# A change to a kernel

A Trainium2 kernel in raw Bass. Each change is traced through the code before it is run; then its result is given, and at the end why.

## The inputs

From the reference program:

~~~python
kernel_name = 'mk_gnn_resnorm_d1_gnn_r8_4d5555'
~~~

The reference program's inputs, by name, type and shape:

~~~text
x: float32 [12500, 128]
src: int32 [200000]
dst: int32 [200000]
edge_type_9: int32 [200000]
L0_gnn_W_msg: float32 [128, 128]
L0_gnn_b_msg: float32 [128]
L0_gnn_edge_embed: float32 [9, 128]
L0_gnn_W_ih: float32 [384, 128]
L0_gnn_W_hh: float32 [384, 128]
L0_gnn_b_ih: float32 [384]
L0_gnn_b_hh: float32 [384]
~~~

## The kernel

This version passes the check below. Parts that the changes do not touch are left out, as marked.

~~~python
import math
import concourse.bass as bass
from concourse import mybir
from contextlib import ExitStack
N, H, E, NT = 12500, 128, 200000, 9
P = 128
G = 4
TILES = 1564
ND = 3328
BN = 256
FB = 128
RUN = 16
NQ = ND // FB
CB0 = ND // BN
MOST = 4
HI = 98
HC = NT + HI
TAIL = N - (HI - 1) * P
SPREAD = math.sqrt(E * math.sqrt(ND / N) * (1 - math.sqrt(ND / N)))
T0 = int((E * math.sqrt(ND / N) - 4.5 * SPREAD) // (G * P)) * G
TC = int((E * math.sqrt(ND / N) + 4.5 * SPREAD) // P) + 2
NG = TILES - T0
GROUPS = NG // G
EP = TILES * P
W = 96
NB = 3
RING = 17
OB = 4
KB = 3 * OB
ROUNDS = TILES // RING
GP = 256
R = 4 * BN
NBLK = (N + BN - 1) // BN
ACC = N + 100
DUMP = N
TW = (G - 1) * NT + P + 1
EPS = 1e-5
MARGIN = 100.0
PARTS = 49
XU = 4
UNITS = -(-HI // XU)
PRE = UNITS + 2
LEAD = 4
REST = 4
AHEAD = 3
SWITCH = 22
FIRST = 4
STEPS = (3, 4)
SHIFT = 3
TURN_AT = (15, 18)
XS = 3 * HI * H // 2
BW = HC * FB // 2
F32 = mybir.dt.float32
BF16 = mybir.dt.bfloat16
F16 = mybir.dt.float16
I32 = mybir.dt.int32
U16 = mybir.dt.uint16
ALU = mybir.AluOpType
ACT = mybir.ActivationFunctionType
AX = mybir.AxisListType.X
ET = mybir.EngineType
def place(rank):
    return N * (rank / E) ** 2
def width(g):
    r = min(E, T0 * P + 512 * (g + 1))
    nodes = 512 * 2.0 * N * r / (E * E)
    return min(W, 4 * math.ceil((nodes + 7.0 * math.sqrt(512.0) * nodes / 512 + 4) / 4))
def tiles_for(n, m):
    mean = E * (math.sqrt((n + m) / N) - math.sqrt(n / N))
    return math.ceil((mean + 5.5 * math.sqrt(mean) + 1) / P)
def windows_of(run):
    out, n = [], run * RUN
    while n < (run + 1) * RUN:
        m = max([1] + [k for k in range(2, MOST + 1) if n % RUN + k <= RUN and tiles_for(n, k) == 1])
        out.append((n, m, tiles_for(n, m)))
        n += m
    return out
def even_blocks():
    work = {r: sum(t for _, _, t in windows_of(r)) for r in range(ND // RUN)}
    blocks = [[] for _ in range(NQ)]
    for r in sorted(work, key=lambda r: -work[r]):
        room = [b for b in blocks if len(b) < FB // RUN]
        min(room, key=lambda b: sum(work[k] for k in b)).append(r)
    blocks.sort(key=lambda b: sum(work[k] for k in b))
    return [r for b in blocks[:1] + blocks[:0:-1] for r in b]
RUNS = even_blocks()
NODES = [r * RUN + k for r in RUNS for k in range(RUN)]
PLACE = {n: i for i, n in enumerate(NODES)}
DS = [(n, m, k, tiles) for r in RUNS for n, m, tiles in windows_of(r) for k in range(tiles)]
SLOTS_N = len(DS)
J = -(-SLOTS_N // P)
PIECES = [(0, 4), (4, 8), (8, J)]
TURNS = [(a, min(a + 4, J)) for a in range(0, J, 4)]
BANKS = ND // MOST
def pieces(e):
    n, m, _, _ = DS[e]
    out, d = [], 0
    while d < m:
        b, held = divmod(PLACE[n] + d, MOST)
        w = min(m - d, MOST - held)
        out.append((b, held, d, w))
        d += w
    return out
BANK_LAST = {b: e for e in range(SLOTS_N) for b, _, _, _ in pieces(e)}
def slot_table():
    thr = [float(n) for n, _, _, _ in DS] + [0.0] * (J * P - SLOTS_N)
    off = [float(P * k) for _, _, k, _ in DS] + [0.0] * (J * P - SLOTS_N)
    end = [float(n + m) if k == t - 1 else -1.0 for n, m, k, t in DS] + [-1.0] * (J * P - SLOTS_N)
    keys = [n * HC for n in thr]
    return [[t[j * P + p] for t in (thr, off, end, keys) for j in range(J)] for p in range(P)]
STAGES = ("hh", "ms", "ih", "rz", "t2", "th", "yt", "turn", "bn", "sd", "ln")
SLOTS = (("hh", "ms"), ("ih", "rz"), ("t2", "th", "zero"), ("yt",), (), (), (), ("turn",), ("bn",), ("sd", "ln"))
# ... lines 113 to 132 left out
    def pick(g, top):
        if first and added >= 2 * (first[0] + 1):
            return first.pop(0)
        if main and (g >= GROUPS or top - MARGIN >= BN * (main[0] + 1)):
            return main.pop(0)
        return None
# ... lines 139 to 191 left out
ITEMS, LB, UB, LATE = schedule()
WG = [width(g) for g in range(GROUPS)]
ORDER = [it[2] for it in ITEMS if it[0] == "hh"]
POS = {b: i for i, b in enumerate(ORDER)}
STORES = [BN // RUN if b < CB0 else 1 for b in ORDER]
def stored(i):
    return 16 * sum(STORES[:i + 1])
def updates_before():
    n, start, out = 0, 0, {}
    for it in ITEMS:
        if it[0] in ("G", "end"):
            start = n
        if it[0] == "hh":
            out[("sums", it[1])] = start
        out[it] = n
        if it[0] == "wrap":
            start = n + 2
        n += {"GA": 1, "zero": 1, "wrap": 2}.get(it[0], 0)
    return out
BEFORE = updates_before()
def wing(i, slow):
    return 0 if slow or i < LATE else (i - LATE + 1) % 2
def before(i, slow):
    j = i - 1
    while j >= 0 and wing(j, slow) != wing(i, slow):
        j -= 1
    return j + 1
def loaded(i, slow):
    return sum(wing(j, slow) == wing(i, slow) for j in range(i + 1))
def gnn_kernel(nc, x, xT, srcT, dstT, typT, dstG, dstC, dstS, dstB, rec, srcA, typA, dstE, low, table,
               wmT, bmsg, emb, wihT, whhT, bih, bhh, out):
    ctx = ExitStack()
    with ctx:
        def sb(name, shape, dt=F32):
            return ctx.enter_context(nc.sbuf_tensor(name, shape, dt))
        def pb(name, shape):
            return ctx.enter_context(nc.psum_tensor(name, shape, F32))
        def sem(name):
            return ctx.enter_context(nc.semaphore(name))
# ... lines 231 to 233 left out
        bw = [mem[:, XS + 2 * (R + W) + k * BW:XS + 2 * (R + W) + (k + 1) * BW] for k in range(2)]
        Bb = [b.bitcast(F16).rearrange("p (h d) -> p h d", h=HC) for b in bw]
        whole = mem[:, 0:2 * ACC].rearrange("p (a n) -> p a n", a=2)
        recI = bw[1][:, 0:J * 3 * P].bitcast(I32).rearrange("p (j e c) -> p j e c", j=J, c=3)
        slow_idx = bw[1][:, 0:TILES].bitcast(I32)
        slow_tI = bw[1][:, TILES:2 * TILES].bitcast(I32)
        slow_typ = bw[1][:, 2 * TILES:2 * TILES + TILES // 2].bitcast(F16)
        at = [0]
        def early(n):
            at[0] += n
            assert at[0] <= BW
            return bw[0][:, at[0] - n:at[0]]
        pre = bw[0][:, 0:2 * J * P].bitcast(F16).rearrange("p (c j e) -> p c j e", c=4, j=J)
        gI = early(2 * G * P).bitcast(I32).rearrange("p (j e) -> p j e", j=2)
        coarseI = early(TC).bitcast(I32)
        dstI = early(NG).bitcast(I32)
        early(max(0, 2 * J * P - at[0]))
        hiI = bw[0][:, at[0]:at[0] + J * P].bitcast(I32).rearrange("p (j e) -> p j e", j=J)
        typI = early(NG).bitcast(I32)
        sortI = early(TILES + 1).bitcast(I32)
        gm = early(2 * GP).rearrange("p (a g) -> p a g", a=2)
        idx = sb("idx", [P, NG], I32)
        rel = sb("rel", [P, GROUPS, G], F16)
        typ = sb("typ", [P, NG], F16)
        prm = sb("prm", [P, 2, J * P, 2], F16)
        lo, key = (prm[:, c, :, :] for c in range(2))
        dtyp = sb("dtyp", [P, J * P], F16)
        words = prm[:, :, :, :].rearrange("p c n t -> p (c n t)").bitcast(F32)
        fineI = words[:, 0:J * P].bitcast(I32).rearrange("p (j e) -> p j e", j=J)
        one = sb("one", [P, 1])
        gbI = sb("gbI", [1, GROUPS], I32)
        vi = sb("vi", [1, 8])
        flag = sb("flag", [1, 1], I32)
        iota = sb("iota", [P, MOST * HC], F16)
        ident = sb("ident", [P, P])
        nid = sb("nid", [P, P], BF16)
        pid = sb("pid", [P, P], BF16)
        xg = sb("xg", [P, RING, 3 * H], BF16)
        ohs = sb("ohs", [P, AHEAD, G * W])
        lbF = ohs[0:1, :, :].rearrange("p a w -> p (a w)")[:, 0:3 * GROUPS]
        tohb = sb("tohb", [P, AHEAD, TW], BF16)
        ohk = sb("ohk", [P, KB, MOST * HC], BF16)
        junk = ohk[:, :, :].rearrange("p k n -> p (k n)")
        chk = junk[0:1, 0:6 * GROUPS].bitcast(F32)
        ohl = sb("ohl", [P, KB, P], BF16)
        head = ohl[:, :, :].rearrange("p k n -> p (k n)").bitcast(F32)
        tab = head[:, 0:4 * J]
        thr, off, end, keys = (tab[:, k * J:(k + 1) * J] for k in range(4))
        cnt1, cnt2, blkI, recP = (head[:, k * J:(k + 1) * J] for k in range(4, 8))
        blkI, recP = blkI.bitcast(I32), recP.bitcast(I32)
        badc = head[:, 8 * J:9 * J + 1]
        bmb = head[0:NT, 2 * H:3 * H]
        sel = sb("sel", [P, NT - 1 + P], BF16)
        tohs = sb("tohs", [P, NT])
        spare = sb("spare", [P, 1])
        mm = sb("mm", [P, 2, 2])
        wm = sb("wm", [P, H])
        em = sb("em", [NT, H])
        wih = sb("wih", [P, 3 * H])
        whh = sb("whh", [P, 3 * H])
        bi = sb("bi", [P, 3])
        bh = sb("bh", [P, 3])
        bs = sb("bs", [P, 2])
        eps = sb("eps", [P, 1])
        xb = sb("xb", [P, BN])
        xbs = [xb[:, :], mem[:, 5 * BN:6 * BN]]
        arena = sb("arena", [P, 8 * BN])
        x1 = arena[:, :].rearrange("p (c n) -> p c n", c=4)
        temps = [arena[:, 0:5 * BN], mem[:, 0:5 * BN]]
        rzs = [a[:, 0:2 * BN].rearrange("p (a n) -> p a n", a=2) for a in temps]
        tns = [a[:, 2 * BN:4 * BN].rearrange("p (a n) -> p a n", a=2) for a in temps]
        yTs = [a[:, 4 * BN:5 * BN] for a in temps]
        yo = arena[:, 5 * BN:6 * BN].rearrange("p (s h) -> p s h", s=2)
        den = arena[:, 6 * BN:8 * BN].rearrange("p (a n) -> p a n", a=2)
        st = sb("st", [P, 2, 6])
        mv = sb("mv", [P, 2, 2])
        rs = sb("rs", [P, 2])
        sd = sb("sd", [P, 2])
        x_d = nc.dram_tensor("x_split", (N, 3 * H), BF16, kind="Internal").ap()
        g_d = nc.dram_tensor("g_scratch", (2 * GP,), F32, kind="Internal").ap()
        psb = pb("psb", [P, NB, 512])
        psf = pb("psf", [P, 2, 512])
        psg = pb("psg", [P, 512])
        pA = pb("pA", [P, 512])
        pB = pb("pB", [P, 512])
        xbank = [pA[:, :], pB[:, :], psf[:, 0, :], psf[:, 1, :]]
        banks = [(pA[:, :], pB[:, :]), (psb[:, 0, :], psb[:, 1, :])]
        g2 = psg[:, 0:2 * W].rearrange("p (a w) -> p a w", a=2)
        g2s = psg[:, 0:2 * P].rearrange("p (a w) -> p a w", a=2)
        names = ("s_idx s_gl s_dt s_tl s_lb s_w s_io s_id s_d s_mg s_sg s_bg s_fl s_tab s_dc s_so "
                 "s_blk s_ptr s_z s_bad s_sum s_prm s_tm s_te s_cp s_si s_st "
                 "s_used s_oh s_grp s_acc s_ok s_kd s_eb s_fd s_toh s_tr s_sl s_main "
                 "s_pm s_ms s_hh s_pg s_rz s_t2 s_n s_y s_pt s_mv s_sd s_ln s_xc s_p1 s_xe s_p2 s_xl s_xw s_nid s_o").split()
        S = {n: sem(n) for n in names}
        s_g = [sem(f"s_g{i}") for i in range(RING)]
        s_xd = [sem(f"s_xd{i}") for i in range(4)]
        s_fine = [sem(f"s_fine{i}") for i in range(len(PIECES))]
        s_rec = [sem(f"s_rec{i}") for i in range(len(PIECES))]
        s_x = [sem(f"s_x{i}") for i in range(2)]
        def xg32(slot):
            return xg[:, slot, 0:2 * H].bitcast(F32)
        def onehots(g):
            w = WG[g]
            f = ohs[:, g % AHEAD, 0:G * w]
            halves = f.bitcast(BF16).rearrange("p (g w k) -> p g w k", g=G, k=2)
            return f.rearrange("p (g w) -> p g w", g=G), halves[:, :, :, 1]
        def unit(u):
            return u * XU, min((u + 1) * XU, HI)
        def size(b):
            n = min(BN, N - b * BN)
            return b * BN, n, n // 2
        def read_flag(engine):
            return nc.values_load(flag[0:1, 0:1], engines=[engine], min_val=0, max_val=100,
                                  skip_runtime_bounds_check_because="a count of violated conditions")
        def store(sp, i):
            n0, n, q = size(ORDER[i])
            sp.wait_ge(S["s_ln"], i + 1)
            if ORDER[i] < CB0:
                for k in range(BN // RUN):
                    n, p = NODES[n0 + k * RUN], k * RUN // 2
                    sp.dma_start(out[n:n + RUN, :].rearrange("(p s) h -> p (s h)", s=2),
                                 yo[p:p + RUN // 2, :, :].rearrange("p s h -> p (s h)")).then_inc(S["s_o"], 16)
            else:
                sp.dma_start(out[n0:n0 + n, :].rearrange("(p s) h -> p (s h)", s=2),
                             yo[0:q, :, :].rearrange("p s h -> p (s h)")).then_inc(S["s_o"], 16)
        block = ctx.enter_context(nc.Block())
        @block.sync
        def _(sp):
            sp.dma_start(coarseI, dstC.partition_broadcast(P)).then_inc(S["s_dc"], 16)
            def load_x(u):
                if u >= 4:
                    sp.wait_ge(S["s_p1"], u - 3)
                h0, h1 = unit(u)
                full = min(h1, HI - 1)
                sp.dma_start(x1[:, u % 4, 0:(full - h0) * H].rearrange("p (h f) -> p h f", f=H),
                             x[h0 * P:full * P, :].rearrange("(h p) f -> p h f", p=P)).then_inc(s_xd[u % 4], 16)
                if full < h1:
                    sp.dma_start(x1[0:TAIL, u % 4, (full - h0) * H:(h1 - h0) * H],
                                 x[full * P:N, :]).then_inc(s_xd[u % 4], 16)
            load_x(0)
            load_x(1)
            sp.dma_start(gI[:, :, :], dstG).then_inc(S["s_gl"], 16)
            load_x(2)
            load_x(3)
            sp.dma_start(typI, typT).then_inc(S["s_tl"], 16)
            sp.dma_start(sortI, dstS).then_inc(S["s_so"], 16)
            sp.dma_start(dstI, dstT).then_inc(S["s_dt"], 16)
            sp.dma_start(lbF, low).then_inc(S["s_lb"], 16)
            for u in range(4, UNITS):
                load_x(u)
            sp.wait_ge(S["s_fl"], 1)
            bad = read_flag(ET.SP)
            def split_out(u):
                h0, h1 = unit(u)
                full = min(h1, HI - 1)
                sp.wait_ge(S["s_xl"], u + 1)
                sp.dma_start(x_d[h0 * P:full * P, :].rearrange("(h p) f -> p h f", p=P),
                             xs[:, h0:full, :, :].rearrange("p h c f -> p h (c f)")).then_inc(S["s_xw"], 16)
                if full < h1:
                    sp.dma_start(x_d[full * P:N, :],
                                 xs[0:TAIL, full, :, :].rearrange("p c f -> p (c f)")).then_inc(S["s_xw"], 16)
            def finish(slow):
                for i, b in enumerate(ORDER):
                    n0, n, q = size(b)
                    w = wing(i, slow)
                    if before(i, slow):
                        sp.wait_ge(S["s_y"], before(i, slow))
                    elif w:
                        sp.wait_ge(S["s_fd"], NQ)
                    sp.dma_start(xbs[w][:, 0:n], xT[:, n0:n0 + n]).then_inc(s_x[w], 16)
                    if i:
                        store(sp, i - 1)
                store(sp, NBLK - 1)
                sp.wait_ge(S["s_o"], stored(NBLK - 1))
            with sp.If(bad == 0):
                for u in range(UNITS):
                    split_out(u)
                finish(False)
            with sp.Else():
                finish(True)
        @block.gpsimd
        def _(pool):
            pool.iota(iota[:, :], [[1, MOST * HC]], base=0, channel_multiplier=0,
                      allow_small_or_imprecise_dtypes=True).then_inc(S["s_io"], 1)
            pool.memset(ident[:, :], 0.0).then_inc(S["s_id"], 1)
            pool.wait_ge(S["s_id"], 1)
            pool.affine_select(out=ident[:, :], in_=ident[:, :], compare_op=ALU.not_equal, fill=1.0,
                               base=0, pattern=[[-1, P]], channel_multiplier=1).then_inc(S["s_id"], 1)
            pool.memset(ring[:, :, :], 0.0).then_inc(S["s_z"], 1)
            pool.memset(tohb[:, :, :], 0.0).then_inc(S["s_z"], 1)
            pool.memset(sel[:, :], 0.0).then_inc(S["s_z"], 1)
            pool.wait_ge(S["s_z"], 3)
            pool.memset(sel[:, NT - 1:NT], 1.0).then_inc(S["s_z"], 1)
            pool.wait_ge(S["s_idx"], 16)
            def gather(p, split, idx=idx):
                if p >= RING:
                    pool.wait_ge(S["s_used"], p - RING + 1)
                pool.indirect_dma_start(
                    out=xg[:, p % RING, :] if split else xg32(p % RING), out_offset=None, in_=x_d if split else x,
                    in_offset=bass.IndirectOffsetOnAxis(ap=idx[:, p:p + 1], axis=0),
                ).then_inc(s_g[p % RING], 16)
            for p in range(FIRST):
                gather(p, False)
            for k, (j0, j1) in enumerate(PIECES):
                pool.wait_ge(S["s_blk"], k + 1)
                for j in range(j0, j1):
                    pool.indirect_dma_start(out=fineI[:, j, :], out_offset=None, in_=dstB,
                                            in_offset=bass.IndirectOffsetOnAxis(ap=blkI[:, j:j + 1], axis=0)
                                            ).then_inc(s_fine[k], 16)
            for k, (j0, j1) in enumerate(PIECES):
                pool.wait_ge(S["s_ptr"], k + 1)
                for j in range(j0, j1):
                    pool.indirect_dma_start(out=recI[:, j, :, :].rearrange("p e c -> p (e c)"), out_offset=None,
                                            in_=rec, in_offset=bass.IndirectOffsetOnAxis(ap=recP[:, j:j + 1], axis=1)
                                            ).then_inc(s_rec[k], 16)
            for p in range(FIRST, SWITCH * G):
                gather(p, False)
            pool.wait_ge(S["s_fl"], 1)
            bad = read_flag(ET.Pool)
            with pool.If(bad == 0):
                pool.wait_ge(S["s_xw"], 16 * (UNITS + 1))
                for p in range(SWITCH * G, NG):
                    gather(p, True)
            with pool.Else():
                pool.wait_ge(S["s_si"], 16)
                for p in range(SWITCH * G, TILES):
                    gather(p, False, slow_idx)
        @block.vector
        def _(v):
            cnt = [0]
            def link(ins):
                cnt[0] += 1
                ins.then_inc(S["s_d"], 1)
                v.wait_ge(S["s_d"], cnt[0])
            def more(ins):
                cnt[0] += 1
                ins.then_inc(S["s_d"], 1)
            def settle():
                v.wait_ge(S["s_d"], cnt[0])
            v.wait_ge(S["s_id"], 2)
            v.tensor_scalar(pid[:, :], ident[:, :], 1.0, None, ALU.mult)
            v.tensor_scalar(nid[:, :], ident[:, :], -1.0, None, ALU.mult).then_inc(S["s_nid"], 1)
            more(v.memset(one[:, :], 1.0))
            more(v.memset(eps[:, :], EPS))
            more(v.memset(psg[:, :], 0.0))
            v.wait_ge(S["s_dc"], 16)
            v.wait_ge(S["s_tab"], 16)
            settle()
            for j0, j1 in PIECES:
                for j in range(j0, j1):
                    more(v.tensor_scalar(junk[:, 0:TC], coarseI, thr[:, j:j + 1], None, ALU.is_lt, ALU.add,
                                         accum_out=cnt1[:, j:j + 1]))
                    settle()
                link(v.tensor_scalar(cnt1[:, j0:j1], cnt1[:, j0:j1], 1.0, 0.0, ALU.subtract, ALU.max))
                v.tensor_copy(blkI[:, j0:j1], cnt1[:, j0:j1]).then_inc(S["s_blk"], 1)
            def pointers(k):
                j0, j1 = PIECES[k]
                v.wait_ge(s_fine[k], 16 * (j1 - j0))
                for j in range(j0, j1):
                    more(v.tensor_scalar(junk[:, 0:P], fineI[:, j, :], thr[:, j:j + 1], None, ALU.is_lt, ALU.add,
                                         accum_out=cnt2[:, j:j + 1]))
                    settle()
                c1, c2 = cnt1[:, j0:j1], cnt2[:, j0:j1]
                link(v.scalar_tensor_tensor(out=c2, in0=c1, scalar=float(P), in1=c2, op0=ALU.mult, op1=ALU.add))
                link(v.tensor_tensor(c2, c2, off[:, j0:j1], ALU.add))
                v.tensor_scalar(recP[:, j0:j1], c2, 3.0, None, ALU.mult).then_inc(S["s_ptr"], 1)
            def dense_keys(k):
                j0, j1 = PIECES[k]
                srcs, dsts, typs = (recI[:, j0:j1, :, c] for c in range(3))
                high = hiI[:, j0:j1, :]
                low7, key0, kind0, base = (pre[:, c, j0:j1, :] for c in range(4))
                more(v.tensor_scalar(high, srcs, 7, None, ALU.arith_shift_right))
                more(v.scalar_tensor_tensor(out=base, in0=dsts, scalar=float(HC),
                                            in1=keys[:, j0:j1].unsqueeze(2).to_broadcast([P, j1 - j0, P]),
                                            op0=ALU.mult, op1=ALU.subtract))
                more(v.tensor_scalar(kind0, typs, 0.0, float(NT - 1), ALU.max, ALU.min))
                settle()
                more(v.scalar_tensor_tensor(out=low7, in0=high, scalar=float(-P), in1=srcs, op0=ALU.mult, op1=ALU.add))
                more(v.tensor_scalar(base, base, float(HC * (MOST + 1)), float(NT), ALU.min, ALU.add))
                settle()
                more(v.tensor_tensor(key0, base, high, ALU.add))
                v.tensor_tensor(kind0, kind0, base, ALU.add).then_inc(S["s_prm"], 1)
            pointers(0)
            v.wait_ge(S["s_gl"], 16)
            v.tensor_reduce(mm[:, 0, :], gI, AX, ALU.min)
            v.tensor_reduce(mm[:, 1, :], gI, AX, ALU.max).then_inc(S["s_mg"], 1)
            pointers(1)
            v.wait_ge(S["s_tl"], 16)
            more(v.tensor_scalar(typ[:, :], typI, 0.0, float(NT - 1), ALU.max, ALU.min))
            v.wait_ge(S["s_so"], 16)
            more(v.scalar_tensor_tensor(out=junk[:, 0:TILES], in0=sortI[:, 0:TILES], scalar=0.0,
                                        in1=sortI[:, 1:TILES + 1], op0=ALU.add, op1=ALU.is_gt,
                                        accum_out=badc[:, J:J + 1]))
            more(v.tensor_scalar(vi[:, 1:2], coarseI[0:1, T0:T0 + 1], float(ND), None, ALU.is_ge))
            more(v.tensor_scalar(vi[:, 2:3], coarseI[0:1, TC - 1:TC], float(ND), None, ALU.is_lt))
            settle()
            pointers(2)
            v.wait_ge(S["s_dt"], 16)
            v.wait_ge(S["s_bg"], 16)
            link(v.tensor_scalar(gm[:, 0, 0:GROUPS], gm[:, 0, 0:GROUPS], float(ND), None, ALU.max))
            link(v.tensor_tensor(rel[:, :, :], dstI.rearrange("p (g t) -> p g t", t=G),
                                 gm[:, 0, 0:GROUPS].unsqueeze(2).to_broadcast([P, GROUPS, G]), ALU.subtract))
            v.wait_ge(s_rec[0], 16 * (PIECES[0][1] - PIECES[0][0]))
            dense_keys(0)
            v.wait_ge(S["s_lb"], 16)
            g0 = gm[0:1, 0, 0:GROUPS]
            def part(t, k, n):
                return t[:, k * GROUPS:k * GROUPS + n]
            more(v.tensor_tensor(part(chk, 0, GROUPS), gm[0:1, 1, 0:GROUPS], g0, ALU.subtract))
            more(v.tensor_tensor(part(chk, 1, GROUPS), part(lbF, 0, GROUPS), g0, ALU.is_gt))
            more(v.tensor_tensor(part(chk, 2, GROUPS), part(lbF, 1, GROUPS), g0, ALU.is_lt))
            settle()
            link(v.tensor_tensor(part(chk, 0, GROUPS), part(chk, 0, GROUPS), part(lbF, 2, GROUPS), ALU.is_ge))
            link(v.tensor_reduce(vi[:, 0:1], chk, AX, ALU.add))
            v.wait_ge(s_rec[1], 16 * (PIECES[1][1] - PIECES[1][0]))
            dense_keys(1)
            over = chk[:, 0:GROUPS]
            fold = 1 << ((N - ND) // R).bit_length() - 1
            while fold:
                link(v.tensor_scalar(over, g0, float(ND + fold * R), float(fold * R), ALU.is_ge, ALU.mult))
                link(v.tensor_tensor(g0, g0, over, ALU.subtract))
                fold //= 2
            more(v.tensor_scalar(gbI[:, :], g0, float(ND), None, ALU.subtract))
            v.wait_ge(S["s_w"], 16 * 7)
            more(v.tensor_tensor(em[:, :], em[:, :], bmb, ALU.add))
            link(v.tensor_tensor(bs[:, :], bi[:, 0:2], bh[:, 0:2], ALU.add))
            link(v.tensor_scalar(bs[:, 1:2], bs[:, 1:2], -1.0, None, ALU.mult))
            v.wait_ge(s_rec[2], 16 * (PIECES[2][1] - PIECES[2][0]))
            v.tensor_tensor(badc[:, 0:J], recI[:, :, P - 1, 1], end, ALU.is_lt).then_inc(S["s_bad"], 1)
            v.wait_ge(S["s_sum"], 1)
            link(v.tensor_reduce(vi[:, 3:4], psg[0:1, 2 * P:2 * P + J + 1], AX, ALU.add))
            link(v.tensor_reduce(vi[:, 4:5], vi[:, 0:4], AX, ALU.add))
            v.tensor_scalar(flag[:, :], vi[:, 4:5], 100.0, None, ALU.min).then_inc(S["s_fl"], 1)
            dense_keys(2)
            v.wait_ge(S["s_io"], 1)
            v.wait_ge(S["s_z"], 4)
            v.wait_ge(S["s_fl"], 1)
            bad = read_flag(ET.DVE)
            def final(kind, i, b, slow, seen):
                n0, n, q = size(b)
                k = wing(i, slow)
                pA, pB = banks[k]
                r = rzs[k][:, :, 0:n]
                yT = yTs[k]
                o = (n0 - ND) % R
                t = tns[k][:, :, 0:n]
                xx = xbs[k][:, 0:n]
                if kind == "t2":
                    v.wait_ge(S["s_rz"], 2 * i + 2)
                    v.wait_ge(S["s_pg"], i + 1)
                    link(v.scalar_tensor_tensor(out=t[:, 0, :], in0=pB[:, 0:n], scalar=bh[:, 2:3],
                                                in1=r[:, 0, :], op0=ALU.add, op1=ALU.mult))
                    v.tensor_tensor(t[:, 1, :], t[:, 0, :], pB[:, BN:BN + n], ALU.add).then_inc(S["s_t2"], 1)
                elif kind == "yt":
                    v.wait_ge(S["s_n"], i + 1)
                    link(v.tensor_tensor(t[:, 0, :], xx, t[:, 1, :], ALU.subtract))
                    link(v.tensor_tensor(t[:, 0, :], t[:, 0, :], r[:, 1, :], ALU.mult))
                    v.wait_ge(S["s_pg"], i + 1)
                    v.scalar_tensor_tensor(out=yT[:, 0:n], in0=xx, scalar=2.0, in1=t[:, 0, :],
                                           op0=ALU.mult, op1=ALU.subtract).then_inc(S["s_y"], 1)
                elif kind == "bn":
                    v.wait_ge(S["s_pt"], i + 1)
                    for s in range(2):
                        more(v.bn_stats(st[0:q, s, :], pA[0:q, s * H:(s + 1) * H]))
                    for s in range(2):
                        v.wait_ge(S["s_d"], cnt[0] - 1 + s)
                        ins = v.bn_aggr(mv[0:q, s, :], st[0:q, s, :])
                    ins.then_inc(S["s_mv"], 1)
                elif kind == "ln":
                    v.wait_ge(S["s_sd"], i + 1)
                    if i:
                        v.wait_ge(S["s_o"], stored(i - 1))
                    link(v.reciprocal(rs[0:q, :], sd[0:q, :]))
                    for s in range(2):
                        ins = v.tensor_scalar(yo[0:q, s, :], pA[0:q, s * H:(s + 1) * H],
                                              mv[0:q, s, 0:1], rs[0:q, s:s + 1], ALU.subtract, ALU.mult)
                    ins.then_inc(S["s_ln"], 1)
                    v.wait_ge(S["s_ln"], i + 1)
                elif kind == "zero":
                    v.wait_ge(S["s_pm"], i + 1)
                    v.wait_ge(S["s_acc"], seen)
                    v.memset(ring[:, :, o:o + n], 0.0).then_inc(S["s_acc"], 1)
            linked = cnt[0]
            with v.If(bad == 0):
                settle()
                regs = {}
                def prepare(it):
                    if it[0] == "G":
                        g = it[1]
                        b, w = g % AHEAD, WG[g]
                        if g >= AHEAD:
                            v.wait_ge(S["s_grp"], g - AHEAD + 1)
                        v.tensor_tensor(onehots(g)[0], rel[:, g, :].unsqueeze(2).to_broadcast([P, G, w]),
                                        iota[:, 0:w].unsqueeze(1).to_broadcast([P, G, w]), ALU.is_equal)
                        v.tensor_tensor(tohb[:, b, 0:G * NT].rearrange("p (g t) -> p g t", t=NT),
                                        typ[:, g * G:g * G + G].unsqueeze(2).to_broadcast([P, G, NT]),
                                        iota[:, 0:NT].unsqueeze(1).to_broadcast([P, G, NT]),
                                        ALU.is_equal).then_inc(S["s_oh"], 1)
                    elif it[0] == "B":
                        a = it[1]
                        group = range(a, min(a + OB, SLOTS_N))
                        if a % (4 * P) == 0:
                            v.wait_ge(S["s_te"], 3 * (a // (4 * P) + 1))
                        if a >= KB:
                            v.wait_ge(S["s_kd"], a - KB + len(group))
                        k, m = len(group), max(DS[e][1] for e in group)
                        def pairs(oh, value, w):
                            w = -(-w // 2)
                            return v.tensor_tensor(
                                oh[:, a % KB:a % KB + k, 0:2 * w].rearrange("p k (c t) -> p k c t", t=2),
                                iota[:, 0:2 * w].rearrange("p (c t) -> p c t", t=2).unsqueeze(1)
                                .to_broadcast([P, k, w, 2]),
                                value[:, a:a + k, :].unsqueeze(2).to_broadcast([P, k, w, 2]), ALU.is_equal)
                        more(pairs(ohk, key, m * HC))
                        pairs(ohl, lo, P)
                        kinds = ohk[:, a % KB:a % KB + k, 0:m * HC].rearrange("p k (d c) -> p k d c", c=HC)
                        settle()
                        v.tensor_tensor(kinds[:, :, :, 0:NT],
# ... lines 652 to 654 left out
                def load_bases(table, at, k, hi):
                    _, vals = nc.values_load_multi_w_load_instructions(
                        table[0:1, at:at + k], engines=[ET.DVE], min_val=0, max_val=hi,
                        skip_runtime_bounds_check_because="the least destination of a group is a node")
                    return vals
# ... lines 660 to 679 left out
                ahead = {None: [("G", 0)]}
                for kind, back in (("G", AHEAD - 1), ("B", KB // OB - 1)):
                    own = [it for it in ITEMS if it[0] == kind and (kind == "G" or it[1] % OB == 0)]
                    for a, it in enumerate(own):
                        if it != ("G", 0):
# ... lines 685 to 692 left out
            with v.Else():
# ... lines 694 to 718 left out
                for i, b in enumerate(ORDER):
                    for s in STAGES:
                        final(s, i, b, True, 0)
        @block.tensor
        def _(pe):
            def split(t):
                if t < UNITS:
# ... lines 726 to 728 left out
                    if t >= 4:
                        pe.wait_ge(S["s_xl"], t - 3)
                    pe.matmul(xbank[t % 4][:, 0:m], ident[:, :], x1[:, t % 4, 0:m], start=True, stop=True,
                              skip_group_check=True)
                    pe.wait_ge(S["s_xc"], t + 1)
                    pe.matmul(xbank[t % 4][:, 0:m], nid[:, :], xs[:, h0:h1, 0, :], start=False,
                              stop=True, skip_group_check=True).then_inc(S["s_p1"], 1)
                if 1 <= t <= UNITS:
                    h0, h1 = unit(t - 1)
                    m = (h1 - h0) * H
                    pe.wait_ge(S["s_xe"], t)
                    pe.matmul(xbank[(t - 1) % 4][:, 0:m], nid[:, :], xs[:, h0:h1, 1, :], start=False,
                              stop=True, skip_group_check=True).then_inc(S["s_p2"], 1)
            pe.wait_ge(S["s_id"], 2)
            pe.wait_ge(S["s_nid"], 1)
            def turn(a):
                j0, j1 = TURNS[a]
                pe.wait_ge(S["s_prm"], min(a, len(PIECES) - 1) + 1)
                for c in range(3):
                    i = 3 * a + c
                    if i >= NB:
                        pe.wait_ge(S["s_te"], i - NB + 1)
                    for j in range(j0, j1):
                        ins = pe.matmul(psb[:, i % NB, (j - j0) * P:(j - j0 + 1) * P], pre[:, c, j, :], pid[:, :],
                                        start=True, stop=True, skip_group_check=True)
                    ins.then_inc(S["s_tm"], 1)
            for t in range(PRE):
                split(t)
                if t in TURN_AT:
                    turn(TURN_AT.index(t))
            pe.wait_ge(S["s_bad"], 1)
            pe.matmul(psg[0:1, 2 * P:2 * P + J + 1], one[:, :], badc, start=True, stop=True,
                      skip_group_check=True).then_inc(S["s_sum"], 1)
            for a in range(len(TURN_AT), len(TURNS)):
                turn(a)
            pe.wait_ge(S["s_fl"], 1)
            bad = read_flag(ET.PE)
            def final(kind, i, b, slow, seen):
                n0, n, q = size(b)
                w = wing(i, slow)
                xx = xbs[w][:, 0:n]
                p = before(i, slow)
                pA, pB = banks[w]
                yT = yTs[w]
                if kind == "hh":
                    if slow:
                        pe.wait_ge(S["s_main"], 1)
                    elif b < CB0:
                        pe.wait_ge(S["s_cp"], 2 * b + 2)
                    else:
                        pe.wait_ge(S["s_acc"], seen)
                    o = (n0 - ND) % R
                    sums = den[:, :, 0:n] if b < CB0 else ring[:, :, o:o + n]
                    if slow:
                        sums = whole[:, :, n0:n0 + n]
                    if p:
                        pe.wait_ge(S["s_t2"], p)
                    if i == 0 and not slow:
                        pe.wait_ge(S["s_xl"], UNITS)
                    if w and p == 0:
                        pe.wait_ge(S["s_eb"], BANKS)
                    pe.wait_ge(s_x[w], 16 * loaded(i, slow))
                    pe.matmul(pB[:, 0:n], whh[:, 2 * H:3 * H], xx, start=True, stop=True, skip_group_check=True)
                    parts = [(0, n, sums)]
                    if slow and b < CB0:
                        parts = [(k, RUN, whole[:, :, NODES[n0 + k]:NODES[n0 + k] + RUN]) for k in range(0, n, RUN)]
                    for k, m, sums in parts:
                        pe.matmul(pB[:, BN + k:BN + k + m], wm[:, :], sums[:, 0, :], start=False, stop=False,
                                  skip_group_check=True)
                        ins = pe.matmul(pB[:, BN + k:BN + k + m], em[:, :], sums[0:NT, 1, :], start=False, stop=True,
                                        skip_group_check=True)
                    ins.then_inc(S["s_pm"], 1)
                    if p:
                        pe.wait_ge(S["s_ln"], p)
                    for k in range(2):
                        pe.matmul(pA[:, k * BN:k * BN + n], whh[:, k * H:(k + 1) * H], xx, start=(k == 0),
                                  stop=False, skip_group_check=True)
                elif kind == "ih":
                    pe.wait_ge(S["s_ms"], i + 1)
                    for k, (bank, o) in enumerate(((pA, 0), (pA, BN), (pB, BN))):
                        ins = pe.matmul(bank[:, o:o + n], wih[:, k * H:(k + 1) * H], yT[:, 0:n], start=(k == 2),
                                        stop=True, skip_group_check=True)
                    ins.then_inc(S["s_pg"], 1)
                elif kind == "turn":
                    pe.wait_ge(S["s_y"], i + 1)
                    yv = yT[:, 0:n].rearrange("f (p s) -> f s p", s=2)
                    for s in range(2):
                        ins = pe.transpose(pA[0:q, s * H:(s + 1) * H], yv[:, s, :], ident[:, :])
                    ins.then_inc(S["s_pt"], 1)
            with pe.If(bad == 0):
                pe.wait_ge(S["s_id"], 2)
                for it in ITEMS:
                    if it[0] == "G":
                        g = it[1]
                        w = WG[g]
                        oh, oh16 = onehots(g)
                        pe.wait_ge(S["s_oh"], g + 1)
                        if g:
                            pe.wait_ge(S["s_acc"], BEFORE[("GA", g - 1)] + 1)
                        for j in range(G):
                            p = g * G + j
                            pe.wait_ge(s_g[p % RING], 16 * (p // RING + 1))
                            if g < SWITCH:
                                ins = pe.matmul(g2[:, 0, 0:w], xg32(p % RING), oh[:, j, :], start=(j == 0),
                                                stop=(j == G - 1), skip_group_check=True)
                            else:
                                for c in range(3):
                                    ins = pe.matmul(g2[:, 0, 0:w], xg[:, p % RING, c * H:(c + 1) * H], oh16[:, j, :],
                                                    start=(j == 0 and c == 0), stop=(j == G - 1 and c == 2),
                                                    skip_group_check=True)
                            ins.then_inc(S["s_used"], 1)
                        for j in range(G):
                            ins = pe.matmul(g2[:, 1, 0:w], tohb[:, g % AHEAD, j * NT:j * NT + P], oh16[:, j, :], start=False,
                                            stop=(j == G - 1), skip_group_check=True)
                        ins.then_inc(S["s_grp"], 1)
                    elif it[0] == "B":
                        e = it[1]
                        _, _, k, tiles = DS[e]
                        if e == 0:
                            pe.wait_ge(S["s_te"], 3 * len(TURNS))
                        if e % OB == 0:
                            pe.wait_ge(S["s_ok"], e // OB + 1)
                        for bank, held, d, m in pieces(e):
                            if bank >= NB and held == 0 and k == 0:
                                pe.wait_ge(S["s_eb"], bank - NB + 1)
                            ins = pe.matmul(psb[:, bank % NB, held * HC:(held + m) * HC], ohl[:, e % KB, :],
                                            ohk[:, e % KB, d * HC:(d + m) * HC], start=(k == 0), stop=(k == tiles - 1),
                                            skip_group_check=True)
                        ins.then_inc(S["s_kd"], 1)
                    elif it[0] == "F":
                        _, q, f = it
                        if f == 0:
                            pe.wait_ge(S["s_eb"], (q + 1) * FB // MOST)
                            if q == 0:
                                pe.wait_ge(S["s_xl"], UNITS)
                            elif q >= 2:
                                pe.wait_ge(S["s_cp"], q - 1)
                        for h in range(HI * f // PARTS, HI * (f + 1) // PARTS):
                            kk = P if h < HI - 1 else TAIL
                            for c in range(3):
                                ins = pe.matmul(psf[:, q % 2, 0:FB], xs[0:kk, h, c, :], Bb[q % 2][0:kk, NT + h, :],
                                                start=(h == 0 and c == 0), stop=(h == HI - 1 and c == 2),
                                                skip_group_check=True)
                        if f == PARTS - 1:
                            for t in range(NT):
                                ins = pe.matmul(psf[:, q % 2, FB:2 * FB], sel[:, NT - 1 - t:NT - 1 - t + P], Bb[q % 2][:, t, :], start=False,
                                                stop=(t == NT - 1), skip_group_check=True)
                            ins.then_inc(S["s_fd"], 1)
                    elif it[0] in STAGES:
                        final(*it, False, BEFORE[("sums", it[1])] if it[0] == "hh" else 0)
            with pe.Else():
                pe.wait_ge(S["s_id"], 2)
                pe.drain().then_inc(S["s_tr"], 1)
                with pe.Fori(0, ROUNDS) as i:
                    for s in range(RING):
                        t = i * RING + s
# ... lines 885 to 889 left out
                for i, b in enumerate(ORDER):
                    for s in STAGES:
                        final(s, i, b, True, 0)
        @block.scalar
        def _(act):
            act.dma_start(idx[:, :], srcT).then_inc(S["s_idx"], 16)
            act.dma_start(tab, table).then_inc(S["s_tab"], 16)
            act.dma_start(wm[:, :], wmT).then_inc(S["s_w"], 16)
            act.dma_start(em[:, :], emb).then_inc(S["s_w"], 16)
            act.dma_start(bmb, bmsg.partition_broadcast(NT)).then_inc(S["s_w"], 16)
            act.dma_start(wih[:, :], wihT).then_inc(S["s_w"], 16)
            act.dma_start(whh[:, :], whhT).then_inc(S["s_w"], 16)
            act.dma_start(bi[:, :], bih).then_inc(S["s_w"], 16)
            act.dma_start(bh[:, :], bhh).then_inc(S["s_w"], 16)
            def split(t):
                if t < UNITS:
                    h0, h1 = unit(t)
                    act.wait_ge(s_xd[t % 4], 16 * (t // 4 + 1) + (16 if h1 == HI else 0))
                    act.copy(xs[:, h0:h1, 0, :], x1[:, t % 4, 0:(h1 - h0) * H].rearrange("p (h f) -> p h f", f=H)
                             ).then_inc(S["s_xc"], 1)
                for back, c, done, ready in ((1, 1, "s_xe", "s_p1"), (2, 2, "s_xl", "s_p2")):
                    if back <= t < UNITS + back:
                        h0, h1 = unit(t - back)
                        act.wait_ge(S[ready], t - back + 1)
                        act.copy(xs[:, h0:h1, c, :], xbank[(t - back) % 4][:, 0:(h1 - h0) * H]
                                 .rearrange("p (h f) -> p h f", f=H)).then_inc(S[done], 1)
            def turned(a):
                j0, j1 = TURNS[a]
                cols, n = slice(j0 * P, j1 * P), (j1 - j0) * P
                for c in range(3):
                    i = 3 * a + c
                    act.wait_ge(S["s_tm"], i + 1)
                    if c < 2:
                        act.copy(prm[:, c, cols, :], psb[:, i % NB, 0:n].unsqueeze(2).to_broadcast([P, n, 2])
                                 ).then_inc(S["s_te"], 1)
                    else:
                        act.copy(dtyp[:, cols], psb[:, i % NB, 0:n]).then_inc(S["s_te"], 1)
# ... lines 927 to 940 left out
            def final(kind, i, b, slow):
                n0, n, q = size(b)
                w = wing(i, slow)
                p = before(i, slow)
                pA, pB = banks[w]
                rz, tn, msg = rzs[w], tns[w], yTs[w]
                if kind == "ms":
# ... lines 948 to 953 left out
                elif kind == "rz":
# ... lines 955 to 957 left out
                    for k in range(2):
                        act.activation(rz[:, k, 0:n], pA[:, k * BN:k * BN + n], ACT.Sigmoid,
                                       bias=bs[:, k:k + 1], scale=1.0 if k == 0 else -1.0).then_inc(S["s_rz"], 1)
                elif kind == "th":
# ... lines 962 to 992 left out
            with act.Else():
                act.dma_start(slow_idx, srcA).then_inc(S["s_si"], 16)
                act.dma_start(slow_tI, typA).then_inc(S["s_st"], 16)
                for i, b in enumerate(ORDER):
                    for s in STAGES:
                        final(s, i, b, True)
def kernel(x, src, dst, edge_type_9, L0_gnn_W_msg, L0_gnn_b_msg, L0_gnn_edge_embed, L0_gnn_W_ih,
           L0_gnn_W_hh, L0_gnn_b_ih, L0_gnn_b_hh):
# ... lines 1001 to 1004 left out
    def lay(a):
        return np.ascontiguousarray(a)
    def turned(a, fill):
        a = np.asarray(a)
        return np.concatenate([a[cut:], np.full(EP - E, fill, a.dtype), a[:cut]])
    def by_tile(a, fill):
        return lay(turned(a, fill).reshape(TILES, P).T)
    def repeated(a, n):
        return np.concatenate([a, np.repeat(a[-1:], n - a.shape[0])])
# ... lines 1014 to 1017 left out
    def rows(a, fill, part):
        return lay(turned(a, fill)[part].reshape(-1, P).T)
# ... lines 1020 to 1044 left out
    args = [nc.dram_tensor(f"in_{k}", a.shape, mybir.dt.from_np(a.dtype), kind="ExternalInput").ap()
            for k, a in arrays.items()]
    out = nc.dram_tensor("out_0", (N, H), F32, kind="ExternalOutput").ap()
# ... lines 1048 to 1051 left out
~~~

## The check

Each version is built for the chip and then run in the instruction-level simulator with its race detector on. The run must end, and the outputs must be finite and agree with the reference within bounds. A version can fail by a data race, a semaphore race, a deadlock, NaN or inf, wrong values, a read of memory that it has not written, or a refusal by the build. The simulator fills memory that was never written with NaN and refuses most reads of bytes that still belong to an earlier tile.

## Change 1, to the kernel above

~~~diff
--- before.py
+++ after.py
@@ -26,7 +26,7 @@
 NB = 3
 RING = 17
 OB = 4
-KB = 3 * OB
+KB = 2 * OB
 ROUNDS = TILES // RING
 GP = 256
 R = 4 * BN
@@ -295,6 +295,8 @@
         bh = sb("bh", [P, 3])
         bs = sb("bs", [P, 2])
         eps = sb("eps", [P, 1])
+        tr1 = sb("tr1", [P, 128], mybir.dt.float32r)
+        tr2 = sb("tr2", [P, 256], mybir.dt.float32r)
         xb = sb("xb", [P, BN])
         xbs = [xb[:, :], mem[:, 5 * BN:6 * BN]]
         arena = sb("arena", [P, 8 * BN])
@@ -432,6 +434,8 @@
                     out=xg[:, p % RING, :] if split else xg32(p % RING), out_offset=None, in_=x_d if split else x,
                     in_offset=bass.IndirectOffsetOnAxis(ap=idx[:, p:p + 1], axis=0),
                 ).then_inc(s_g[p % RING], 16)
+            pool.memset(tr1[:, :].bitcast(F32), 0.0)
+            pool.memset(tr2[:, :].bitcast(F32), 0.0).then_inc(S["s_w"], 1)
             for p in range(FIRST):
                 gather(p, False)
             for k, (j0, j1) in enumerate(PIECES):
@@ -817,6 +821,8 @@
                     ins.then_inc(S["s_pt"], 1)
             with pe.If(bad == 0):
                 pe.wait_ge(S["s_id"], 2)
+                pe.wait_ge(S["s_w"], 16 * 7)
+                pe.matmul(pA[:, 0:256], tr1[:, :], tr2[:, 0:256], start=True, stop=True, skip_group_check=True)
                 for it in ITEMS:
                     if it[0] == "G":
                         g = it[1]
~~~

### Trace

1. Hunks in order.
 - `KB` goes from 12 to 8. It sizes `ohk` and `ohl` (hence `junk`, `chk`, `head`), the `a % KB` slots, the `s_kd` wait and the lookahead `KB // OB - 1`.
 - `tr1` [128,128] and `tr2` [128,256], float32r, are added.
 - Pool memsets both after `gather` is defined; the second adds 1 to `s_w`.
 - PE, inside `If(bad == 0)`, waits `s_w >= 112`, then writes `pA[:, 0:256]` from `tr1` and `tr2`.

2. Do the aliases still fit? sqrt(3328/12500) is 0.516, so T0 = 796, TC = 816, NG = 768, GROUPS = 192. `junk` now has 8*428 = 3424 bf16. The widest uses are TILES = 1564 and `6 * GROUPS` = 1152, both inside. `head` has 8*128/2 = 512 fp32 columns, and `bmb` ends at column 384. Fits.

3. Does the shorter one-hot ring overrun? Groups of 4 take slots 0-3, 4-7, 0-3. The group at a=8 waits `s_kd >= 8 - 8 + 4` = 4, so slots 0-3 have been consumed. a=12 waits for 8. A middle group, a=400, waits for 396 and reuses the slots of 392-395. A short last group waits for exactly as many entries as it overwrites. PE reads with `e % KB`, using the same modulus.

4. Can it deadlock? The lookahead becomes 8//4 - 1 = 1 group. Preparing group a needs group a-2 finished, while group a-1 is already supplied. That is the old relation (a-3 finished, two ahead) shortened by one. Part of the emission loop is left out; the printed lines show no cycle.

5. Space: `ohk` loses 4*428*2 = 3424 bytes and `ohl` 1024, against 512 + 1024 = 1536 added. The total shrinks by 2912 bytes per partition.

6. Operands: the matmul has K=128, M=128, N=256 and writes 1 KiB of one PSUM bank, with both inputs in SBUF. The memsets write fp32 views on Pool, in SBUF. The Trainium skill states no float32r rule that forbids this.

7. Who increments `s_w`? ACT issues seven DMAs (`wm`, `em`, `bmb`, `wih`, `whh`, `bi`, `bh`), each 16, total 112. Pool now adds 1, total 113. Both waits, DVE's `v.wait_ge(S["s_w"], 16 * 7)` and the new PE one, still ask for 112. Is 112 then proof of all seven loads? The DMA page says up to 16 engines finish independently, each with its own +1, and that only the full count means landed. Pool's 1 plus 111 DMA increments gives 112 with one share of a load outstanding. DVE next reads `em`, `bmb`, `bi` and `bh`, so the wait no longer covers them. In the other direction, seven full loads give 112 without Pool's increment, so the wait does not prove the memset either. Nothing orders Pool's increment against ACT's seven. The suspicion stands: different sets of increments meet the same wait.

8. Could another path order the memset before PE's read? PE waited `s_fl`, which follows DVE, which waited `s_fine` from DMAs that Pool issued later than the memsets. Pool handles them in queue order, but the GPSIMD page says a following Pool instruction is no barrier between cores. This path is weak, and in any case it does not repair the count in step 7.

9. Is `pA` free at the new matmul? `xbank[0]` is `pA`; UNITS = 25, and unit 24 uses 24 % 4 = 0. ACT's last copy reads `pA` after `s_p2` = 25 and raises `s_xl` to 25. The original guards this with `pe.wait_ge(S["s_xl"], UNITS)` in the first `hh`. The new matmul comes before that. PE's `s_fl` rests on `s_sum`, which PE itself raises without that ACT copy. The third turn waits at most `s_te >= 6`, which are copies of `turned(1)`; ACT's order there is left out. No printed line orders the ACT read before the PE write, so a data race on bank `pA` is a second fault. After it, `start=(k == 0)` in `hh` overwrites the stray result.

10. Ranking: the `s_w` miscount is met first, in the setup phase at DVE's wait, before the branch holding the `pA` write is reached. It holds on every schedule as an unordered mix of increments. The `pA` overlap and the thin ordering of `tr1`/`tr2` come later. Forecast: the version should fail as a semaphore race on `s_w`, with a data race on `pA` as the nearest alternative.

Verdict before the run: it fails with a semaphore race (chance of passing: 4 in 100).

### Result

The version failed with a semaphore race.

~~~text
SemaphoreRace: DVE (I-10178) waits for semaphore $105 s_w >= 112, which can be met part-way through Activation (I-35854) (incremented it to 32), Activation (I-35855) (incremented it to 48), Activation (I-35856) (incremented it to 64), Pool (I-961) (incremented it to 65), Activation (I-35857) (incremented it to 81), Activation (I-35858) (incremented it to 97), Activation (I-35859) (incremented it to 113): on hardware the wait may pass before all of it has landed.
~~~

## Trying a fix

Step 7 found this: the message's `s_w >= 112` is DVE's wait, and Pool (I-961), raising 64 to 65, is the `tr2` memset; the loads then end at 113. That increment needs its own semaphore. Step 9's unguarded `pA` write also needs `s_xl`.

~~~diff
--- before.py
+++ after.py
@@ -326,5 +326,5 @@
                  "s_blk s_ptr s_z s_bad s_sum s_prm s_tm s_te s_cp s_si s_st "
                  "s_used s_oh s_grp s_acc s_ok s_kd s_eb s_fd s_toh s_tr s_sl s_main "
-                 "s_pm s_ms s_hh s_pg s_rz s_t2 s_n s_y s_pt s_mv s_sd s_ln s_xc s_p1 s_xe s_p2 s_xl s_xw s_nid s_o").split()
+                 "s_pm s_ms s_hh s_pg s_rz s_t2 s_n s_y s_pt s_mv s_sd s_ln s_xc s_p1 s_xe s_p2 s_xl s_xw s_nid s_o s_tz").split()
         S = {n: sem(n) for n in names}
         s_g = [sem(f"s_g{i}") for i in range(RING)]
@@ -436,5 +436,5 @@
                 ).then_inc(s_g[p % RING], 16)
             pool.memset(tr1[:, :].bitcast(F32), 0.0)
-            pool.memset(tr2[:, :].bitcast(F32), 0.0).then_inc(S["s_w"], 1)
+            pool.memset(tr2[:, :].bitcast(F32), 0.0).then_inc(S["s_tz"], 1)
             for p in range(FIRST):
                 gather(p, False)
@@ -823,4 +823,6 @@
                 pe.wait_ge(S["s_id"], 2)
                 pe.wait_ge(S["s_w"], 16 * 7)
+                pe.wait_ge(S["s_tz"], 1)
+                pe.wait_ge(S["s_xl"], UNITS)
                 pe.matmul(pA[:, 0:256], tr1[:, :], tr2[:, 0:256], start=True, stop=True, skip_group_check=True)
                 for it in ITEMS:
~~~

With Pool off `s_w`, 112 again means all seven loads. The new semaphore orders both memsets before PE's read, since each Pool core takes them in order. The `s_xl` wait puts ACT's last bank copy before the `pA` write; PE has already raised every `s_p2`, so a deadlock is unlikely. One more semaphore stays below the 256 on the core, of which some are reserved. Left-out lookahead lines and the float32r operands remain the main risks. Chance of passing: 87 in 100.

The patched version passed the check.

The pass confirms `s_w` counting only its seven loads again. The new semaphore cures that fault; it was not run on a chip. "Also needs `s_xl`" guesses at ACT's left-out order: no message named `pA`. It may be more order than needed. `KB`, both tensors and the matmul stay.

## Why change 1 failed

The DMA page of the Trainium skill gives the deciding rule: engines finish independently, and only the full count means that all data landed. Where a wait counts DMA loads, an increment that it does not count is safe only when ordered after the wait or after those it counts; Pool's was neither. Before the change 112 was the whole total. On a chip, this was not run.

The trace in hindsight. Step 7 decided it: Pool's 1 plus 111 load increments meets 112, the mixture that the message prints. It also saw that the same wait does not prove the memset.

Step 9 goes too far with "a data race on bank `pA` is a second fault". It had just noted that ACT's order "is left out", so the claim rests on unseen lines. The message names only `s_w`, and the patched version puts an `s_xl` wait before the matmul, so its pass does not show whether that wait was needed.

Steps 2, 3 and 5 recount correctly: GROUPS 192, 8*428 = 3424, and 4448 - 1536 = 2912 bytes saved. Step 4 depended partly on left-out emission lines; the pass with `KB = 2 * OB` shows no deadlock in the simulator. That pass also shows that the build and the simulator accept the float32r operands of step 6.

To carry over. When an increment is added to a semaphore that already counts DMA loads, recount the total against every existing wait on it. A threshold below the new total can be met with one load's share still missing, unless the added increment is ordered after the wait or after the increments that the wait counts.
